# A change to a kernel

A Trainium2 kernel in raw Bass. Each change is traced through the code before it is run; then its result is given, and at the end why.

## The inputs

From the reference program:

~~~python
kernel_name = 'mk_xattn_ffn_d1_seqx_r2_c2380f'
_drawn_inputs = setup_inputs
def setup_inputs(seed: int=0):
    np.random.seed(seed)
    _w = jnp.asarray
    def _rec_inputs():
        import jax
        import jax.numpy as jnp
        _rk = jax.random.key(seed)
        x = -0.0003929 + 0.9999 * jax.random.normal(jax.random.fold_in(_rk, 1), (8, 512, 2048), jnp.float32)
        _lenS = 512 - jax.random.randint(jax.random.fold_in(_rk, 7), (8,), 0, max(1, 512 // 4) + 1, jnp.int32)
        _lenS2 = 512 - jax.random.randint(jax.random.fold_in(_rk, 8), (8,), 0, max(1, 512 // 4) + 1, jnp.int32)
        _ctx_4096P = jax.random.normal(jax.random.fold_in(_rk, 11), (8, 16, 2048), jnp.float32)
        _ctx_4096c = jax.random.dirichlet(jax.random.fold_in(_rk, 511), 0.3 * jnp.ones((16,), jnp.float32), (8, 512))
        _ctx_4096t = jnp.einsum('bsk,bkd->bsd', _ctx_4096c, _ctx_4096P)
        _ctx_4096t = _ctx_4096t * jax.lax.rsqrt(jnp.mean(jnp.square(_ctx_4096t)) + 1e-12) * 0.953939
        ctx_4096 = 2.81802e-05 + 1.00001 * (_ctx_4096t + 0.3 * jax.random.normal(jax.random.fold_in(_rk, 611), (8, 512, 2048), jnp.float32))
        return (x, ctx_4096)
    x, ctx_4096 = _rec_inputs()
    def _L0_xattn_setup():
        import jax, jax.numpy as jnp
        import numpy as np
        EMB_DIM = 256
        HEADS = 8
        key = jax.random.key(seed)
        kq, kk, kv = jax.random.split(key, 3)
        B, C, N = (8, EMB_DIM, 2048)
        q = jax.random.normal(kq, (B, C, N), dtype=jnp.float32)
        k = jax.random.normal(kk, (B, C, N), dtype=jnp.float32)
        v = jax.random.normal(kv, (B, C, N), dtype=jnp.float32)
        return {'q': q, 'k': k, 'v': v}
    _L0_xattn_all = _L0_xattn_setup()
    _L0_xattn_in = {k: v for k, v in _L0_xattn_all.items() if k in ()}
    del _L0_xattn_all
    def _L0_ffn_setup():
        import jax, jax.numpy as jnp
        import numpy as np
        LORA_SCALE = 16.0 / jnp.sqrt(16.0)
        TOP_K = 2
        key = jax.random.key(seed)
        k1, k2, k3, k4 = jax.random.split(key, 4)
        B_, S, D, O, E, R = (4, 1024, 2048, 2048, 4, 16)
        x = jax.random.normal(k1, (B_, S, D), dtype=jnp.float32)
        router_w = jax.random.normal(k2, (E, D), dtype=jnp.float32) * 0.02
        A = jax.random.normal(k3, (E, R, D), dtype=jnp.float32) * 0.02
        B = jax.random.normal(k4, (O,), dtype=jnp.float32)
        B = jax.random.normal(k4, (E, O, R), dtype=jnp.float32) * 0.02
        return {'x': x, 'router_w': router_w, 'A': A, 'B': B}
    _L0_ffn_all = _L0_ffn_setup()
    _L0_ffn_in = {k: v for k, v in _L0_ffn_all.items() if k in ('router_w', 'A', 'B')}
    del _L0_ffn_all
    return {'x': x, 'ctx_4096': ctx_4096, 'L0_ffn_router_w': _L0_ffn_in['router_w'], 'L0_ffn_A': _L0_ffn_in['A'], 'L0_ffn_B': _L0_ffn_in['B']}
def setup_inputs(seed=0):
    import zlib
    import numpy as np
    out = dict(_drawn_inputs(seed))
    spreads = {}
    factors = {}
    for name, (base, spread) in spreads.items():
        noise = np.random.default_rng([zlib.crc32(name.encode()), seed]).standard_normal(out[name].shape)
        drawn = base * np.exp(spread * noise) if base else spread * noise
        out[name] = jnp.asarray(drawn.astype(out[name].dtype))
    for name, factor in factors.items():
        out[name] = (out[name] * factor).astype(out[name].dtype)
    return out
~~~

## The kernel

This version passes the check below.

~~~python
from contextlib import ExitStack
import concourse.bass as bass
from concourse import mybir
P = 128
ALU = mybir.AluOpType
ACT = mybir.ActivationFunctionType
AX = mybir.AxisListType
F32 = mybir.dt.float32
F32R = mybir.dt.float32r
BF16 = mybir.dt.bfloat16
EPS = 1e-5
LORA_SCALE = 4.0
G = 4
CH = 4
NCH = G * CH
DH = 64
E = 4
R = 16
ER = E * R
NQ = ER + E + 1
COL_SUM = ER + E
COL_SQ = 72
COL_BEATS = 74
COL_RANK = COL_BEATS + 2 * E * E
COL_GREC = COL_RANK + E
COL_GSCALE = COL_GREC + 2
COL_MID = COL_GSCALE + 2
VW = P + 2
C_IDENT = 0
C_ONES = P
C_ORDER = 2 * P
C_HALF = 2 * P + 2 * E * E
C_WIDTH = C_HALF + 2
def after(eng, sem, value):
    if value > 0:
        eng.wait_ge(sem, value)
def xattn_lora_moe_kernel(nc, x, xt, ctxt, wt, bt, consts, out):
    N = x.shape[-1]
    NT = x.shape[0] * x.shape[1] // P
    NP = NT // 2
    W = N // G
    H2 = N // 2
    assert W == CH * P and N == NCH * P and P == 2 * DH and NT % 2 == 0
    x_rows = x.rearrange("b c n -> (b c) n")
    FIRST = -8
    LAST = 4 * (NT - 1) + 29
    with ExitStack() as stack:
        def sb(name, shape, dt=F32):
            return stack.enter_context(nc.sbuf_tensor(name, shape, dt))
        def bank(name, shape=(P, 512)):
            return stack.enter_context(nc.psum_tensor(name, list(shape), F32))
        def sem(name):
            return stack.enter_context(nc.semaphore(name))
        ctx_sb = sb("ctx_sb", [P, 4, NCH // 2, VW, 2])
        ek_sb = sb("ek_sb", [P, 2, NCH, P])
        x_sb = sb("x_sb", [P, 4, N])
        y_sb = sb("y_sb", [P, 8, NCH, P])
        attnT = sb("attnT", [P, 4, W])
        sq_a = sb("sq_a", [P, 2, H2])
        sq_b = sb("sq_b", [P, H2])
        sq_sum = sb("sq_sum", [P, 2, P])
        junk = sb("junk", [P, N], BF16)
        max_n = sb("max_n", [P, 2, P])
        kmax = sb("kmax", [P, 2])
        kmax_row = sb("kmax_row", [P, 2, P])
        kv_sb = sb("kv_sb", [P, 2, DH + 2])
        rden = sb("rden", [P, 2, CH])
        rz = sb("rz", [P, 2])
        x_sum = sb("x_sum", [P, 4])
        negmean1 = sb("negmean1", [P, 4])
        x_sq = sb("x_sq", [P, 4])
        var1e = sb("var1e", [P, 4])
        rstd1 = sb("rstd1", [P, 4])
        nbias1 = sb("nbias1", [P, 4])
        negmean2 = sb("negmean2", [P, 2])
        ex2 = sb("ex2", [P, 2])
        mean_sq = sb("mean_sq", [P, 2])
        var2e = sb("var2e", [P, 2])
        rstd2 = sb("rstd2", [P, 2])
        logits = sb("logits", [P, 2, E])
        lmax = sb("lmax", [P, 2])
        below_max = sb("below_max", [P, 2, E])
        beats_m = sb("beats_m", [P, 2, E, 2 * E])
        gexp = sb("gexp", [P, 2, E])
        gsel = sb("gsel", [P, 2, E])
        gsum = sb("gsum", [P, 2])
        gates = sb("gates", [P, 2, E])
        mid = sb("mid", [P, 2, 2 * ER])
        midT = sb("midT", [P, 2, 2 * P], F32R)
        cst = sb("cst", [P, C_WIDTH])
        w_sb = sb("w_sb", [P, NCH, NQ])
        w_mean = sb("w_mean", [P, ER + E])
        b_hi = sb("b_hi", [P, N], F32R)
        b_lo = sb("b_lo", [P, N], F32R)
        ident = cst[:, C_IDENT:C_IDENT + P]
        ones = cst[:, C_ONES:C_ONES + P]
        order_mask = cst[:, C_ORDER:C_ORDER + 2 * E * E]
        minus_half = cst[:, C_HALF:C_HALF + 1]
        b_rows = sq_a[:].rearrange("p h n -> p (h n)")
        kv_ps = [bank("kv_ps0"), bank("kv_ps1")]
        raw_ps = [bank("raw_ps0", (P, 2, 256)), bank("raw_ps1", (P, 2, 256))]
        num_ps = bank("num_ps", (P, 2, 512))
        delta_ps = bank("delta_ps")
        turn_ps = bank("turn_ps")
        ctx_landed = [sem(f"ctx_landed{i}") for i in range(4)]
        x_landed = [sem(f"x_landed{i}") for i in range(4)]
        y_landed = [sem(f"y_landed{i}") for i in range(8)]
        out_stored = [sem(f"out_stored{i}") for i in range(8)]
        last_stored = sem("last_stored")
        cst_landed = sem("cst_landed")
        w_landed = sem("w_landed")
        b_landed = sem("b_landed")
        maxT_done = sem("maxT_done")
        kmaxT_done = sem("kmaxT_done")
        kv_done = sem("kv_done")
        num_done = sem("num_done")
        raw_done = sem("raw_done")
        sq_done = sem("sq_done")
        sq_halved = sem("sq_halved")
        sq_folded = sem("sq_folded")
        sq_summed = sem("sq_summed")
        midT_done = sem("midT_done")
        delta_done = sem("delta_done")
        w_summed = sem("w_summed")
        tables_loaded = sem("tables_loaded")
        row_made = sem("row_made")
        x_summed = sem("x_summed")
        x_squared = sem("x_squared")
        ek_made = sem("ek_made")
        q_made = sem("q_made")
        sq_made = sem("sq_made")
        kv_copied = sem("kv_copied")
        gexp_made = sem("gexp_made")
        hi_made = sem("hi_made")
        w_mean_made = sem("w_mean_made")
        b_hi_made = sem("b_hi_made")
        max_made = sem("max_made")
        kmax_made = sem("kmax_made")
        negmean1_made = sem("negmean1_made")
        var1e_made = sem("var1e_made")
        nbias1_made = sem("nbias1_made")
        rz_made = sem("rz_made")
        rden_made = sem("rden_made")
        attn_made = sem("attn_made")
        out_made = sem("out_made")
        b_lo_made = sem("b_lo_made")
        negmean2_made = sem("negmean2_made")
        ex2_made = sem("ex2_made")
        w_centred = sem("w_centred")
        logits_made = sem("logits_made")
        lmax_made = sem("lmax_made")
        below_made = sem("below_made")
        beats_made = sem("beats_made")
        beats_masked = sem("beats_masked")
        rank_made = sem("rank_made")
        gsel_made = sem("gsel_made")
        gsum_made = sem("gsum_made")
        grec_made = sem("grec_made")
        gscale_made = sem("gscale_made")
        gates_made = sem("gates_made")
        mid_made = sem("mid_made")
        lo_made = sem("lo_made")
        kv_ones_made = sem("kv_ones_made")
        shifted = sem("shifted")
        x1_made = sem("x1_made")
        rstd1_made = sem("rstd1_made")
        mean_sq_made = sem("mean_sq_made")
        var2e_made = sem("var2e_made")
        rstd2_made = sem("rstd2_made")
        def tile_at(q, offset):
            t, g = divmod(q - offset, 4)
            return (t, g) if 0 <= t < NT else (None, g)
        def pair_at(q, offset):
            p, r = divmod(q - 4 - offset, 8)
            return p if r == 0 and 0 <= p < NP else None
        def delta_at(q):
            p, i = divmod(q - 21, 8)
            return (p, i) if 0 <= p < NP else (None, i)
        def chunks(g):
            return slice(g * CH, (g + 1) * CH)
        def cols(g):
            return slice(g * W, (g + 1) * W)
        def pair_slots(p):
            return slice(2 * (p % 4), 2 * (p % 4) + 2)
        block = stack.enter_context(nc.Block())
        @block.sync
        def _(sp):
            PIECES = 2
            CP = NCH // 2 // PIECES
            XW = N // PIECES
            YC = NCH // PIECES
            def load_ctx(t, k):
                c = slice(k * CP, (k + 1) * CP)
                sp.dma_start(ctx_sb[:, t % 4, c, :, :].rearrange("p a c b -> p a (c b)"),
                             ctxt[t][:, c, :, :].rearrange("p a c b -> p a (c b)")).then_inc(ctx_landed[t % 4], 16)
            def load_x(t, k):
                c = slice(k * XW, (k + 1) * XW)
                sp.dma_start(x_sb[:, t % 4, c], x_rows[t * P:(t + 1) * P, c]).then_inc(x_landed[t % 4], 16)
            def load_y(t, k):
                c = slice(k * YC, (k + 1) * YC)
                sp.dma_start(y_sb[:, t % 8, c, :], xt[t][:, c, :]).then_inc(y_landed[t % 8], 16)
            def store(t, k):
                c = slice(k * YC, (k + 1) * YC)
                sp.dma_start(out[t, :, c, :].rearrange("p j c -> p (j c)"),
                             y_sb[:, t % 8, c, :].rearrange("p j c -> p (j c)")).then_inc(out_stored[t % 8], 16)
            def store_last(i):
                c = slice(2 * i, 2 * i + 2)
                sp.dma_start(out[NT - 2:NT, :, c, :].rearrange("t p j c -> p t (j c)"),
                             y_sb[:, pair_slots(NP - 1), c, :].rearrange("p t j c -> p t (j c)")
                             ).then_inc(last_stored, 16)
            def whole(load, t):
                for k in range(PIECES):
                    load(t, k)
            def quarters_done(q, offset):
                return min(q - offset + 1, 4 * NT)
            sp.dma_start(cst[:], consts).then_inc(cst_landed, 16)
            whole(load_ctx, 0)
            whole(load_x, 0)
            whole(load_ctx, 1)
            sp.dma_start(w_sb[:], wt).then_inc(w_landed, 16)
            whole(load_x, 1)
            whole(load_ctx, 2)
            whole(load_y, 0)
            sp.dma_start(b_rows, bt).then_inc(b_landed, 16)
            whole(load_y, 1)
            whole(load_x, 2)
            whole(load_ctx, 3)
            STEP = 4 // PIECES
            for q in range(0, 4 * NT + 28, STEP):
                last = q + STEP - 1
                p, r = divmod(q - 26, 8)
                if 0 <= p < NP - 1:
                    t, k = 2 * p + r // STEP % 2, r // (2 * STEP)
                    after(sp, raw_done, quarters_done(q - 1, 7))
                    sp.wait_ge(out_made, 8 * p + 8 // PIECES * (k + 1))
                    store(t, k)
                t, r = divmod(q + 10, 4)
                if 3 <= t < NT:
                    after(sp, num_done, 4 * (t - 4) + r + STEP)
                    load_x(t, r // STEP)
                t, r = divmod(q, 4)
                if 2 <= t < NT:
                    after(sp, raw_done, quarters_done(q, 7))
                    if t >= 8:
                        sp.wait_ge(out_stored[t % 8], 16 * PIECES * (t // 8))
                    load_y(t, r // STEP)
                t, r = divmod(q + 16, 4)
                if t < NT:
                    sp.wait_ge(kv_done, 4 * (t - 4) + r + STEP)
                    load_ctx(t, r // STEP)
            for i in range(8):
                sp.wait_ge(out_made, 8 * (NP - 1) + i + 1)
                store_last(i)
            for k in range(8):
                uses = len(range(k, NT - 2, 8))
                sp.wait_ge(out_stored[k], 16 * PIECES * uses)
            sp.wait_ge(last_stored, 16 * 8)
        @block.gpsimd
        def _(pool):
            def shift(t, g):
                if t is None:
                    return
                if g == 0:
                    pool.wait_ge(row_made, t + 1)
                after(pool, kv_done, 4 * (t - 2) + g + 1)
                pool.tensor_tensor(ek_sb[:, t % 2, chunks(g), :].rearrange("p (a b) c -> p a b c", b=2),
                                   ctx_sb[:, t % 4, 2 * g:2 * g + 2, 1:P + 1, :].rearrange("p a c b -> p a b c"),
                                   kmax_row[:, t % 2, :].unsqueeze(1).unsqueeze(1).to_broadcast([P, 2, 2, P]),
                                   ALU.subtract).then_inc(shifted, 1)
            def add_x(t, g):
                if t is None:
                    return
                if g == 0:
                    pool.wait_ge(y_landed[t % 8], 32 * (t // 8 + 1))
                pool.wait_ge(attn_made, 4 * t + g + 1)
                y = y_sb[:, t % 8, chunks(g), :].rearrange("p j c -> p (j c)")
                pool.tensor_tensor(y, attnT[:, g, :], y, ALU.add).then_inc(x1_made, 1)
            def root1(q):
                t, g = tile_at(q, 0)
                if t is None or g:
                    return
                i = t % 4
                pool.wait_ge(var1e_made, t + 1)
                pool.tensor_tensor(rstd1[:, i:i + 1], var1e[:, i:i + 1], minus_half, ALU.pow).then_inc(rstd1_made, 1)
            def root2(q):
                p = pair_at(q, 13)
                if p is None:
                    return
                pool.wait_ge(negmean2_made, p + 1)
                pool.tensor_tensor(mean_sq[:], negmean2[:], negmean2[:], ALU.mult).then_inc(mean_sq_made, 1)
                pool.wait_ge(ex2_made, p + 1)
                pool.wait_ge(mean_sq_made, p + 1)
                pool.tensor_tensor(var2e[:], ex2[:], mean_sq[:], ALU.subtract).then_inc(var2e_made, 1)
                pool.wait_ge(var2e_made, p + 1)
                pool.tensor_tensor(rstd2[:], var2e[:], minus_half.to_broadcast([P, 2]),
                                   ALU.pow).then_inc(rstd2_made, 1)
            pool.memset(kv_sb[:], 1.0).then_inc(kv_ones_made, 1)
            pool.wait_ge(cst_landed, 16)
            for q in range(FIRST, LAST + 1):
                root1(q)
                shift(*tile_at(q, -3))
                root2(q)
                add_x(*tile_at(q, 5))
        @block.tensor
        def _(pe):
            def turn_max(q):
                t, g = tile_at(q, -4)
                if t is None or g:
                    return
                pe.wait_ge(max_made, 4 * t + 4)
                after(pe, row_made, t)
                pe.transpose(turn_ps[:, 0:P], max_n[:, t % 2, :], ident).then_inc(maxT_done, 1)
            def spread_kmax(q):
                t, g = tile_at(q, -3)
                if t is None or g:
                    return
                pe.wait_ge(kmax_made, t + 1)
                pe.transpose(turn_ps[:, P:2 * P], kmax[:, t % 2:t % 2 + 1].to_broadcast([P, P]),
                             ident).then_inc(kmaxT_done, 1)
            def kv(t, g):
                if t is None:
                    return
                if g == 0:
                    after(pe, kv_copied, t - 1)
                    after(pe, sq_summed, min(t - 2, NT))
                if g % 2 == 0:
                    pe.wait_ge(ek_made, 2 * t + g // 2 + 1)
                for j in range(g * CH, (g + 1) * CH):
                    for h in range(2):
                        d = slice(h * DH, (h + 1) * DH)
                        v = slice(h * (DH + 1), (h + 1) * (DH + 1))
                        mm = pe.matmul(kv_ps[t % 2][d, h:h + DH + 1], ek_sb[:, t % 2, j, d],
                                       ctx_sb[:, t % 4, j // 2, v, j % 2],
                                       start=(j == 0), stop=(j == NCH - 1), skip_group_check=True)
                mm.then_inc(kv_done, 1)
            def numerator(t, g):
                if t is None:
                    return
                if g == 0:
                    pe.wait_ge(kv_copied, t + 1)
                if g % 2 == 0:
                    pe.wait_ge(q_made, 2 * t + g // 2 + 1)
                after(pe, attn_made, 4 * t + g)
                for j in range(CH):
                    c = g * CH + j
                    for h in range(2):
                        d = slice(h * DH, (h + 1) * DH)
                        for half in range(2):
                            n = slice(half * DH, (half + 1) * DH)
                            mm = pe.matmul(num_ps[n, h, j * (DH + 1):(j + 1) * (DH + 1)],
                                           x_sb[d, t % 4, c * P + half * DH:c * P + (half + 1) * DH],
                                           kv_sb[d, t % 2, 0:DH + 1], start=True, stop=True, skip_group_check=True)
                mm.then_inc(num_done, 1)
            def project(t, g):
                if t is None:
                    return
                p, odd = divmod(t, 2)
                if g == 0:
                    after(pe, lo_made, p - 1)
                    if t == 0:
                        pe.wait_ge(w_centred, 1)
                pe.wait_ge(x1_made, 4 * t + g + 1)
                for j in range(g * CH, (g + 1) * CH):
                    for half in range(2):
                        c = slice(half * DH, (half + 1) * DH)
                        mm = pe.matmul(raw_ps[p % 2][c, odd, 0:NQ], y_sb[:, t % 8, j, c], w_sb[:, j, :],
                                       start=(odd == 0 and j == 0), stop=(j == NCH - 1), skip_group_check=True)
                mm.then_inc(raw_done, 1)
            def fold_squares(q):
                t, g = tile_at(q, 10)
                if t is None or g:
                    return
                pe.wait_ge(sq_halved, t + 1)
                after(pe, kv_copied, min(t + 2, NT))
                for k in range(2):
                    for s in range(4):
                        at = (4 * k + s) * P
                        mm = pe.matmul(kv_ps[(t + 1) % 2][32 * s:32 * s + 32, 2 * P:3 * P], ones[:, 0:32],
                                       sq_b[:, at:at + P], start=(k == 0), stop=(k == 1), skip_group_check=True)
                mm.then_inc(sq_folded, 1)
            def sum_squares(q):
                t, g = tile_at(q, 12)
                if t is None or g:
                    return
                p, odd = divmod(t, 2)
                pe.wait_ge(sq_summed, t + 1)
                pe.matmul(raw_ps[p % 2][:, odd, COL_SQ:COL_SQ + 2], sq_sum[:, t % 2, :], ones[:, 0:2],
                          start=False, stop=True, skip_group_check=True).then_inc(sq_done, 1)
            def turn_mid(q):
                p = pair_at(q, 15)
                if p is None:
                    return
                pe.wait_ge(mid_made, 2 * p + 2)
                for d in range(2):
                    pe.transpose(raw_ps[p % 2][:, d, COL_MID:COL_MID + P], mid[:, d, :], ident).then_inc(midT_done, 1)
            def delta(p, i):
                if p is None:
                    return
                if i == 0:
                    pe.wait_ge(lo_made, p + 1)
                    if p == 0:
                        pe.wait_ge(b_hi_made, 1)
                        pe.wait_ge(b_lo_made, 4)
                after(pe, out_made, 8 * p + i)
                for k in range(2):
                    j = 2 * i + k
                    to = delta_ps[:, k * 2 * P:(k + 1) * 2 * P]
                    pe.matmul(to, b_hi[:, j * P:(j + 1) * P], midT[:, p % 2, :], start=True, stop=False)
                    mm = pe.matmul(to, b_lo[:, j * P:(j + 1) * P], midT[:, p % 2, :], start=False, stop=True)
                mm.then_inc(delta_done, 1)
            def sum_w():
                pe.wait_ge(w_landed, 16)
                for j in range(NCH):
                    mm = pe.matmul(raw_ps[1][:, 0, 0:NQ], ones, w_sb[:, j, :], start=(j == 0), stop=(j == NCH - 1))
                mm.then_inc(w_summed, 1)
            pe.wait_ge(cst_landed, 16)
            for _ in range(40):
                pe.transpose(raw_ps[0][:, 0, 0:P], ident, ident)
            for q in range(FIRST, LAST + 1):
                delta(*delta_at(q))
                turn_max(q)
                spread_kmax(q)
                sum_squares(q)
                if q == 1:
                    sum_w()
                numerator(*tile_at(q, 5))
                kv(*tile_at(q, 0))
                project(*tile_at(q, 7))
                fold_squares(q)
                turn_mid(q)
        @block.scalar
        def _(act):
            def spread_row(t):
                if not 0 <= t < NT:
                    return
                act.wait_ge(kmaxT_done, t + 1)
                after(act, shifted, 4 * (t - 1))
                act.activation(kmax_row[:, t % 2, :], turn_ps[:, P:2 * P], ACT.Copy).then_inc(row_made, 1)
            def sum_x(t):
                if not 0 <= t < NT:
                    return
                act.wait_ge(x_landed[t % 4], 32 * (t // 4 + 1))
                after(act, x_squared, t)
                act.activation(junk[:], x_sb[:, t % 4, :], ACT.Copy,
                               accum_out=x_sum[:, t % 4:t % 4 + 1]).then_inc(x_summed, 1)
            def square_x(t):
                if not 0 <= t < NT:
                    return
                act.wait_ge(negmean1_made, t + 1)
                act.activation(junk[:], x_sb[:, t % 4, :], ACT.Square, bias=negmean1[:, t % 4:t % 4 + 1],
                               accum_out=x_sq[:, t % 4:t % 4 + 1]).then_inc(x_squared, 1)
            def keys(t, h):
                if not 0 <= t < NT:
                    return
                act.wait_ge(shifted, 4 * t + 2 * h + 2)
                k = ek_sb[:, t % 2, 8 * h:8 * h + 8, :].rearrange("p j c -> p (j c)")
                act.activation(k, k, ACT.Exp).then_inc(ek_made, 1)
            def queries(t, h):
                if not 0 <= t < NT:
                    return
                act.wait_ge(nbias1_made, t + 1)
                half = x_sb[:, t % 4, h * H2:(h + 1) * H2]
                act.activation(half, half, ACT.Exp, bias=nbias1[:, t % 4:t % 4 + 1],
                               scale=rstd1[:, t % 4:t % 4 + 1]).then_inc(q_made, 1)
            def square_x1(t, h):
                if not 0 <= t < NT:
                    return
                act.wait_ge(x1_made, 4 * t + 2 * h + 2)
                after(act, sq_folded, t if h else t - 1)
                if t == 0 and h == 0:
                    act.wait_ge(b_lo_made, 4)
                to = sq_b[:] if h else sq_a[:, t % 2, :]
                act.activation(to, y_sb[:, t % 8, 8 * h:8 * h + 8, :].rearrange("p j c -> p (j c)"),
                               ACT.Square).then_inc(sq_made, 1)
            def copy_kv(t):
                if not 0 <= t < NT:
                    return
                act.wait_ge(rz_made, 2 * t + 2)
                after(act, num_done, 4 * (t - 1))
                if t == 0:
                    act.wait_ge(kv_ones_made, 1)
                act.activation(kv_sb[:, t % 2, 0:DH], kv_ps[t % 2][:, 1:DH + 1], ACT.Copy,
                               scale=rz[:, t % 2:t % 2 + 1]).then_inc(kv_copied, 1)
            def copy_squares(t):
                if not 0 <= t < NT:
                    return
                act.wait_ge(sq_folded, t + 1)
                after(act, sq_done, t - 1)
                act.activation(sq_sum[:, t % 2, :], kv_ps[(t + 1) % 2][:, 2 * P:3 * P], ACT.Copy,
                               scale=1.0 / 32.0).then_inc(sq_summed, 1)
            def gate_exp(q):
                p = pair_at(q, 14)
                if p is None:
                    return
                act.wait_ge(rstd2_made, p + 1)
                act.wait_ge(below_made, p + 1)
                for d in range(2):
                    act.activation(gexp[:, d, :], below_max[:, d, :], ACT.Exp,
                                   scale=rstd2[:, d:d + 1]).then_inc(gexp_made, 1)
            def mid_high(q):
                p = pair_at(q, 16)
                if p is None:
                    return
                act.wait_ge(midT_done, 2 * p + 2)
                after(act, delta_done, 8 * (p - 1))
                act.activation(midT[:, p % 2, :].rearrange("p (d c) -> p d c", d=2),
                               raw_ps[p % 2][:, :, COL_MID:COL_MID + P], ACT.Copy).then_inc(hi_made, 1)
            act.wait_ge(cst_landed, 16)
            act.activation(junk[:, 0:P], ident, ACT.Exp).then_inc(tables_loaded, 1)
            act.wait_ge(tables_loaded, 1)
            for q in range(FIRST, LAST + 1):
                T, r = divmod(q, 4)
                if r == 0:
                    mid_high(q)
                    square_x1(T - 2, 0)
                    copy_kv(T - 1)
                    sum_x(T + 1)
                if r == 1:
                    spread_row(T + 1)
                    keys(T, 1)
                    square_x1(T - 2, 1)
                    queries(T - 1, 1)
                if r == 2:
                    gate_exp(q)
                    square_x(T + 1)
                if r == 3:
                    copy_squares(T - 2)
                    keys(T + 1, 0)
                    queries(T, 0)
                if q == 2:
                    act.wait_ge(w_summed, 1)
                    act.activation(w_mean[:], raw_ps[1][:, 0, 0:ER + E], ACT.Copy,
                                   scale=1.0 / N).then_inc(w_mean_made, 1)
                if q == 0:
                    act.wait_ge(b_landed, 16)
                    act.activation(b_hi[:], b_rows, ACT.Copy).then_inc(b_hi_made, 1)
        @block.vector
        def _(dve):
            def max_part(t, g):
                if t is None:
                    return
                if g == 0:
                    dve.wait_ge(ctx_landed[t % 4], 32 * (t // 4 + 1))
                    after(dve, maxT_done, t - 1)
                c = slice(g * 32, (g + 1) * 32)
                dve.tensor_reduce(max_n[:, t % 2, c], ctx_sb[:, t % 4, :, 1 + g * 32:33 + g * 32, :].rearrange("p a c b -> p c a b"), AX.XY,
                                  ALU.max).then_inc(max_made, 1)
            def max_whole(q):
                t, g = tile_at(q, -4)
                if t is None or g:
                    return
                dve.wait_ge(maxT_done, t + 1)
                after(dve, kmaxT_done, t - 1)
                dve.tensor_reduce(kmax[:, t % 2:t % 2 + 1], turn_ps[:, 0:P], AX.X, ALU.max).then_inc(kmax_made, 1)
            def ln1_mean(q):
                t, g = tile_at(q, -3)
                if t is None or g:
                    return
                dve.wait_ge(x_summed, t + 1)
                dve.tensor_scalar(negmean1[:, t % 4:t % 4 + 1], x_sum[:, t % 4:t % 4 + 1], -1.0 / N, None,
                                  ALU.mult).then_inc(negmean1_made, 1)
            def ln1_var(q):
                t, g = tile_at(q, -1)
                if t is None or g:
                    return
                dve.wait_ge(x_squared, t + 1)
                dve.tensor_scalar(var1e[:, t % 4:t % 4 + 1], x_sq[:, t % 4:t % 4 + 1], 1.0 / N, EPS, ALU.mult,
                                  ALU.add).then_inc(var1e_made, 1)
            def ln1_bias(q):
                t, g = tile_at(q, 1)
                if t is None or g:
                    return
                i = t % 4
                dve.wait_ge(rstd1_made, t + 1)
                dve.tensor_scalar(nbias1[:, i:i + 1], negmean1[:, i:i + 1], rstd1[:, i:i + 1], None,
                                  ALU.mult).then_inc(nbias1_made, 1)
            def halve_squares(q):
                t, g = tile_at(q, 10)
                if t is None or g:
                    return
                dve.wait_ge(sq_made, 2 * t + 2)
                dve.tensor_tensor(sq_b[:], sq_b[:], sq_a[:, t % 2, :], ALU.add).then_inc(sq_halved, 1)
            def kv_recip(q):
                t, g = tile_at(q, 4)
                if t is None or g:
                    return
                dve.wait_ge(kv_done, 4 * t + 4)
                after(dve, kv_copied, t - 1)
                for h in range(2):
                    d = slice(h * DH, (h + 1) * DH)
                    den = h * (DH + 1)
                    dve.reciprocal(rz[d, t % 2:t % 2 + 1], kv_ps[t % 2][d, den:den + 1]).then_inc(rz_made, 1)
            heads = num_ps[:, :, 0:4 * (DH + 1)].rearrange("p b (k w) -> p b k w", w=DH + 1)
            def normalise(t, g):
                if t is None:
                    return
                dve.wait_ge(num_done, 4 * t + g + 1)
                dve.reciprocal(rden[:], heads[:, :, :, DH]).then_inc(rden_made, 1)
                dve.wait_ge(rden_made, 4 * t + g + 1)
                after(dve, x1_made, 4 * (t - 1) + g + 1)
                dve.tensor_tensor(attnT[:, g, :].rearrange("p (k b d) -> p b k d", b=2, d=DH),
                                  heads[:, :, :, 0:DH], rden[:].unsqueeze(3).to_broadcast([P, 2, CH, DH]),
                                  ALU.mult).then_inc(attn_made, 1)
            def add_delta(p, i):
                if p is None:
                    return
                dve.wait_ge(delta_done, 8 * p + i + 1)
                y = y_sb[:, pair_slots(p), 2 * i:2 * i + 2, :]
                dve.tensor_tensor(y, delta_ps[:].rearrange("p (j t c) -> p t j c", j=2, t=2), y,
                                  ALU.add).then_inc(out_made, 1)
            def gate_centre(p):
                raw = raw_ps[p % 2]
                dve.wait_ge(raw_done, 8 * p + 8)
                dve.wait_ge(sq_done, 2 * p + 2)
                dve.tensor_scalar(negmean2[:], raw[:, :, COL_SUM], -1.0 / N, None, ALU.mult).then_inc(negmean2_made, 1)
                dve.tensor_scalar(ex2[:], raw[:, :, COL_SQ], 1.0 / N, EPS, ALU.mult, ALU.add).then_inc(ex2_made, 1)
            def gate_logits(p):
                lg = raw_ps[p % 2][:, :, ER:ER + E]
                dve.wait_ge(raw_done, 8 * p + 8)
                dve.tensor_copy(logits[:], lg).then_inc(logits_made, 1)
                dve.tensor_reduce(lmax[:], lg, AX.X, ALU.max).then_inc(lmax_made, 1)
            def gate_below(p):
                dve.wait_ge(lmax_made, p + 1)
                dve.tensor_tensor(below_max[:], raw_ps[p % 2][:, :, ER:ER + E],
                                  lmax[:].unsqueeze(2).to_broadcast([P, 2, E]), ALU.subtract).then_inc(below_made, 1)
            def centre_weights():
                dve.wait_ge(w_mean_made, 1)
                w = w_sb[:, :, 0:ER + E]
                dve.tensor_tensor(w, w, w_mean[:].unsqueeze(1).to_broadcast([P, NCH, ER + E]),
                                  ALU.subtract).then_inc(w_centred, 1)
            def beats(p):
                return raw_ps[p % 2][:, :, COL_BEATS:COL_BEATS + 2 * E * E].rearrange("p t (i j) -> p t i j", i=E)
            def gate_beats(p, part):
                dve.wait_ge(logits_made, p + 1)
                them = raw_ps[p % 2][:, :, ER:ER + E].unsqueeze(2).to_broadcast([P, 2, E, E])
                it = logits[:].unsqueeze(3).to_broadcast([P, 2, E, E])
                dve.tensor_tensor(beats(p)[:, :, :, part * E:(part + 1) * E], them, it,
                                  ALU.is_ge if part else ALU.is_gt).then_inc(beats_made, 1)
            def gate_mask(p):
                dve.wait_ge(beats_made, 2 * p + 2)
                dve.tensor_tensor(beats_m[:].rearrange("p t i j -> p t (i j)"),
                                  raw_ps[p % 2][:, :, COL_BEATS:COL_BEATS + 2 * E * E],
                                  order_mask.unsqueeze(1).to_broadcast([P, 2, 2 * E * E]),
                                  ALU.mult).then_inc(beats_masked, 1)
            def rank(p):
                return raw_ps[p % 2][:, :, COL_RANK:COL_RANK + E]
            def gate_rank(p):
                dve.wait_ge(beats_masked, p + 1)
                dve.tensor_reduce(rank(p), beats_m[:], AX.X, ALU.add).then_inc(rank_made, 1)
            def gate_select(p):
                dve.wait_ge(rank_made, p + 1)
                dve.wait_ge(gexp_made, 2 * p + 2)
                dve.scalar_tensor_tensor(out=gsel[:], in0=rank(p), scalar=2.0, in1=gexp[:], op0=ALU.is_lt,
                                         op1=ALU.mult).then_inc(gsel_made, 1)
            def gate_sum(p):
                dve.wait_ge(gsel_made, p + 1)
                dve.tensor_reduce(gsum[:], gsel[:], AX.X, ALU.add).then_inc(gsum_made, 1)
            def gate_scale(p):
                grec = raw_ps[p % 2][:, :, COL_GREC]
                gscale = raw_ps[p % 2][:, :, COL_GSCALE]
                dve.wait_ge(gsum_made, p + 1)
                dve.reciprocal(grec, gsum[:]).then_inc(grec_made, 1)
                dve.wait_ge(grec_made, p + 1)
                dve.scalar_tensor_tensor(out=gscale, in0=grec, scalar=LORA_SCALE, in1=rstd2[:], op0=ALU.mult,
                                         op1=ALU.mult).then_inc(gscale_made, 1)
                dve.wait_ge(gscale_made, p + 1)
                dve.tensor_tensor(gates[:], gscale.unsqueeze(2).to_broadcast([P, 2, E]), gsel[:],
                                  ALU.mult).then_inc(gates_made, 1)
            def gate_mid(p):
                dve.wait_ge(gates_made, p + 1)
                after(dve, midT_done, 2 * p)
                for d in range(2):
                    dve.tensor_tensor(
                        mid[:, d, :].rearrange("p (k e r) -> p k e r", k=2, e=E),
                        raw_ps[p % 2][:, d, 0:ER].rearrange("p (e r) -> p e r", e=E).unsqueeze(1)
                        .to_broadcast([P, 2, E, R]),
                        gates[:, d, :].unsqueeze(1).unsqueeze(3).to_broadcast([P, 2, E, R]),
                        ALU.mult).then_inc(mid_made, 1)
            def mid_low(q):
                p = pair_at(q, 16)
                if p is None:
                    return
                dve.wait_ge(hi_made, p + 1)
                rows = slice(ER, 2 * ER)
                low = midT[rows, p % 2, :].rearrange("p (d c) -> p d c", d=2)
                dve.tensor_tensor(low, raw_ps[p % 2][rows, :, COL_MID:COL_MID + P], low.bitcast(F32),
                                  ALU.subtract).then_inc(lo_made, 1)
            for q in range(FIRST, LAST + 1):
                early = q < 0
                if early:
                    max_whole(q)
                a, b, c = pair_at(q, 13), pair_at(q, 14), pair_at(q, 15)
                if b is not None:
                    gate_beats(b, 0)
                if c is not None:
                    gate_mid(c)
                max_part(*tile_at(q, -8))
                halve_squares(q)
                kv_recip(q)
                if a is not None:
                    gate_centre(a)
                if b is not None:
                    gate_beats(b, 1)
                    gate_mask(b)
                if not early:
                    max_whole(q)
                mid_low(q)
                add_delta(*delta_at(q))
                if a is not None:
                    gate_logits(a)
                if b is not None:
                    gate_rank(b)
                normalise(*tile_at(q, 5))
                if a is not None:
                    gate_below(a)
                if b is not None:
                    gate_select(b)
                    gate_sum(b)
                    gate_scale(b)
                ln1_mean(q)
                ln1_var(q)
                ln1_bias(q)
                if q == 4:
                    centre_weights()
                if 0 <= q < 4:
                    if q == 0:
                        dve.wait_ge(b_hi_made, 1)
                    dve.tensor_tensor(b_lo[:, cols(q)], b_rows[:, cols(q)], b_hi[:, cols(q)].bitcast(F32),
                                      ALU.subtract).then_inc(b_lo_made, 1)
_INS = ["x", "ctx_4096", "L0_ffn_router_w", "L0_ffn_A", "L0_ffn_B"]
def _layout(x, ctx, router_w, A, B):
    import numpy as np
    nb, c, n = x.shape
    nt = nb * c // P
    def turned(a):
        return np.asarray(a).reshape(nt, P, NCH, P).transpose(0, 3, 2, 1)
    ctxt = np.ones((nt, P, NCH // 2, VW, 2), np.float32)
    ctxt[..., 1:P + 1, :] = turned(ctx).reshape(nt, P, NCH // 2, 2, P).transpose(0, 1, 2, 4, 3)
    wt = np.ones((P, NCH, NQ), np.float32)
    wt[..., 0:ER] = np.asarray(A).reshape(ER, NCH, P).transpose(2, 1, 0)
    wt[..., ER:ER + E] = np.asarray(router_w).reshape(E, NCH, P).transpose(2, 1, 0)
    b = np.asarray(B).transpose(0, 2, 1).reshape(ER, n)
    bt = np.concatenate([b, b], axis=0)
    consts = np.zeros((P, C_WIDTH), np.float32)
    consts[:, C_IDENT:C_IDENT + P] = np.eye(P, dtype=np.float32)
    consts[:, C_ONES:C_ONES + P] = 1.0
    order = np.zeros((E, 2 * E), np.float32)
    for e in range(E):
        order[e, e + 1:E] = 1.0
        order[e, E:E + e] = 1.0
    consts[:, C_ORDER:C_ORDER + 2 * E * E] = order.reshape(-1)
    consts[:, C_HALF:C_HALF + 2] = -0.5
    return {"x": x, "xt": turned(x), "ctxt": ctxt, "wt": wt, "bt": bt, "consts": consts}
def kernel(**inputs):
    import numpy as np
    import concourse.bacc as _bacc
    from concourse import mybir as _mybir
    from concourse.bass_utils import run_bass_kernel_spmd as _run
    nc = _bacc.Bacc("TRN2", target_bir_lowering=False, num_devices=1)
    laid = _layout(*[np.ascontiguousarray(inputs[name]) for name in _INS])
    arrays, args = {}, []
    for name, a in laid.items():
        a = np.ascontiguousarray(a)
        arrays[f"in_{name}_dram"] = a
        args.append(nc.dram_tensor(f"in_{name}_dram", a.shape, _mybir.dt.from_np(a.dtype), kind="ExternalInput").ap())
    shape = laid["xt"].shape
    args.append(nc.dram_tensor("out_0_dram", shape, _mybir.dt.float32, kind="ExternalOutput").ap())
    xattn_lora_moe_kernel(nc, *args)
    r = _run(nc, [arrays], core_ids=[0])
    turned = np.asarray(r.results[0]["out_0_dram"]).reshape(shape)
    return np.ascontiguousarray(turned.transpose(0, 3, 2, 1)).reshape(inputs["x"].shape)
~~~

## The check

Each version is built for the chip and then run in the instruction-level simulator with its race detector on. The run must end, and the outputs must be finite and agree with the reference within bounds. A version can fail by a data race, a semaphore race, a deadlock, NaN or inf, wrong values, a read of memory that it has not written, or a refusal by the build. The simulator fills memory that was never written with NaN and refuses most reads of bytes that still belong to an earlier tile.

## Change 1, to the kernel above

~~~diff
--- before.py
+++ after.py
@@ -66,6 +66,8 @@
         kv_sb = sb("kv_sb", [P, 2, DH + 2])
         rden = sb("rden", [P, 2, CH])
         rz = sb("rz", [P, 2])
+        bn_parts = sb("bn_parts", [P, 4, G, 6])
+        bn_out = sb("bn_out", [P, 4, 2])
         x_sum = sb("x_sum", [P, 4])
         negmean1 = sb("negmean1", [P, 4])
         x_sq = sb("x_sq", [P, 4])
@@ -100,8 +102,8 @@
         kv_ps = [bank("kv_ps0"), bank("kv_ps1")]
         raw_ps = [bank("raw_ps0", (P, 2, 256)), bank("raw_ps1", (P, 2, 256))]
         num_ps = bank("num_ps", (P, 2, 512))
-        delta_ps = bank("delta_ps")
-        turn_ps = bank("turn_ps")
+        delta_ps = [bank("delta_ps0"), bank("delta_ps1")]
+        max_ps = num_ps[:, 0, 3 * P:4 * P]
         ctx_landed = [sem(f"ctx_landed{i}") for i in range(4)]
         x_landed = [sem(f"x_landed{i}") for i in range(4)]
         y_landed = [sem(f"y_landed{i}") for i in range(8)]
@@ -116,7 +118,6 @@
         num_done = sem("num_done")
         raw_done = sem("raw_done")
         sq_done = sem("sq_done")
-        sq_halved = sem("sq_halved")
         sq_folded = sem("sq_folded")
         sq_summed = sem("sq_summed")
         midT_done = sem("midT_done")
@@ -136,6 +137,8 @@
         b_hi_made = sem("b_hi_made")
         max_made = sem("max_made")
         kmax_made = sem("kmax_made")
+        bn_parts_made = sem("bn_parts_made")
+        bn_made = sem("bn_made")
         negmean1_made = sem("negmean1_made")
         var1e_made = sem("var1e_made")
         nbias1_made = sem("nbias1_made")
@@ -228,7 +231,7 @@
             STEP = 4 // PIECES
             for q in range(0, 4 * NT + 28, STEP):
                 last = q + STEP - 1
-                p, r = divmod(q - 26, 8)
+                p, r = divmod(q - 24, 8)
                 if 0 <= p < NP - 1:
                     t, k = 2 * p + r // STEP % 2, r // (2 * STEP)
                     after(sp, raw_done, quarters_done(q - 1, 7))
@@ -308,14 +311,15 @@
                 if t is None or g:
                     return
                 pe.wait_ge(max_made, 4 * t + 4)
-                after(pe, row_made, t)
-                pe.transpose(turn_ps[:, 0:P], max_n[:, t % 2, :], ident).then_inc(maxT_done, 1)
+                after(pe, attn_made, 4 * (t - 3) + 3)
+                pe.transpose(max_ps, max_n[:, t % 2, :], ident).then_inc(maxT_done, 1)
             def spread_kmax(q):
                 t, g = tile_at(q, -3)
                 if t is None or g:
                     return
                 pe.wait_ge(kmax_made, t + 1)
-                pe.transpose(turn_ps[:, P:2 * P], kmax[:, t % 2:t % 2 + 1].to_broadcast([P, P]),
+                after(pe, kv_copied, t - 1)
+                pe.transpose(kv_ps[t % 2][:, P:2 * P], kmax[:, t % 2:t % 2 + 1].to_broadcast([P, P]),
                              ident).then_inc(kmaxT_done, 1)
             def kv(t, g):
                 if t is None:
@@ -338,6 +342,7 @@
                     return
                 if g == 0:
                     pe.wait_ge(kv_copied, t + 1)
+                    pe.wait_ge(kmax_made, min(t + 3, NT))
                 if g % 2 == 0:
                     pe.wait_ge(q_made, 2 * t + g // 2 + 1)
                 after(pe, attn_made, 4 * t + g)
@@ -370,13 +375,15 @@
                 t, g = tile_at(q, 10)
                 if t is None or g:
                     return
-                pe.wait_ge(sq_halved, t + 1)
+                pe.wait_ge(sq_made, 2 * t + 2)
                 after(pe, kv_copied, min(t + 2, NT))
-                for k in range(2):
+                after(pe, row_made, min(t + 4, NT))
+                for k in range(NCH // 4):
                     for s in range(4):
-                        at = (4 * k + s) * P
+                        sq = sq_b if k >= 2 else sq_a[:, t % 2, :]
+                        at = (4 * k + s) % 8 * P
                         mm = pe.matmul(kv_ps[(t + 1) % 2][32 * s:32 * s + 32, 2 * P:3 * P], ones[:, 0:32],
-                                       sq_b[:, at:at + P], start=(k == 0), stop=(k == 1), skip_group_check=True)
+                                       sq[:, at:at + P], start=(k == 0), stop=(k == 3), skip_group_check=True)
                 mm.then_inc(sq_folded, 1)
             def sum_squares(q):
                 t, g = tile_at(q, 12)
@@ -401,10 +408,10 @@
                     if p == 0:
                         pe.wait_ge(b_hi_made, 1)
                         pe.wait_ge(b_lo_made, 4)
-                after(pe, out_made, 8 * p + i)
+                after(pe, out_made, 8 * p + i - 1)
                 for k in range(2):
                     j = 2 * i + k
-                    to = delta_ps[:, k * 2 * P:(k + 1) * 2 * P]
+                    to = delta_ps[i % 2][:, k * 2 * P:(k + 1) * 2 * P]
                     pe.matmul(to, b_hi[:, j * P:(j + 1) * P], midT[:, p % 2, :], start=True, stop=False)
                     mm = pe.matmul(to, b_lo[:, j * P:(j + 1) * P], midT[:, p % 2, :], start=False, stop=True)
                 mm.then_inc(delta_done, 1)
@@ -419,11 +426,11 @@
             for q in range(FIRST, LAST + 1):
                 delta(*delta_at(q))
                 turn_max(q)
-                spread_kmax(q)
                 sum_squares(q)
                 if q == 1:
                     sum_w()
                 numerator(*tile_at(q, 5))
+                spread_kmax(q)
                 kv(*tile_at(q, 0))
                 project(*tile_at(q, 7))
                 fold_squares(q)
@@ -435,18 +442,18 @@
                     return
                 act.wait_ge(kmaxT_done, t + 1)
                 after(act, shifted, 4 * (t - 1))
-                act.activation(kmax_row[:, t % 2, :], turn_ps[:, P:2 * P], ACT.Copy).then_inc(row_made, 1)
+                act.activation(kmax_row[:, t % 2, :], kv_ps[t % 2][:, P:2 * P], ACT.Copy).then_inc(row_made, 1)
             def sum_x(t):
-                if not 0 <= t < NT:
+                if not 0 <= t < NT or t % 2 == 0:
                     return
                 act.wait_ge(x_landed[t % 4], 32 * (t // 4 + 1))
-                after(act, x_squared, t)
+                after(act, x_squared, t // 2)
                 act.activation(junk[:], x_sb[:, t % 4, :], ACT.Copy,
                                accum_out=x_sum[:, t % 4:t % 4 + 1]).then_inc(x_summed, 1)
             def square_x(t):
-                if not 0 <= t < NT:
-                    return
-                act.wait_ge(negmean1_made, t + 1)
+                if not 0 <= t < NT or t % 2 == 0:
+                    return
+                act.wait_ge(negmean1_made, t // 2 + 1)
                 act.activation(junk[:], x_sb[:, t % 4, :], ACT.Square, bias=negmean1[:, t % 4:t % 4 + 1],
                                accum_out=x_sq[:, t % 4:t % 4 + 1]).then_inc(x_squared, 1)
             def keys(t, h):
@@ -516,8 +523,8 @@
                     copy_kv(T - 1)
                     sum_x(T + 1)
                 if r == 1:
+                    keys(T, 1)
                     spread_row(T + 1)
-                    keys(T, 1)
                     square_x1(T - 2, 1)
                     queries(T - 1, 1)
                 if r == 2:
@@ -550,36 +557,48 @@
                 if t is None or g:
                     return
                 dve.wait_ge(maxT_done, t + 1)
+                after(dve, num_done, 4 * (t - 3) + 4)
                 after(dve, kmaxT_done, t - 1)
-                dve.tensor_reduce(kmax[:, t % 2:t % 2 + 1], turn_ps[:, 0:P], AX.X, ALU.max).then_inc(kmax_made, 1)
+                dve.tensor_reduce(kmax[:, t % 2:t % 2 + 1], max_ps, AX.X, ALU.max).then_inc(kmax_made, 1)
+            def bn_part(t, g):
+                if t is None or t % 2:
+                    return
+                if g == 0:
+                    dve.wait_ge(x_landed[t % 4], 32 * (t // 4 + 1))
+                dve.bn_stats(bn_parts[:, t % 4, g, :], x_sb[:, t % 4, cols(g)]).then_inc(bn_parts_made, 1)
             def ln1_mean(q):
                 t, g = tile_at(q, -3)
-                if t is None or g:
-                    return
-                dve.wait_ge(x_summed, t + 1)
+                if t is None or g or t % 2 == 0:
+                    return
+                dve.wait_ge(x_summed, t // 2 + 1)
                 dve.tensor_scalar(negmean1[:, t % 4:t % 4 + 1], x_sum[:, t % 4:t % 4 + 1], -1.0 / N, None,
                                   ALU.mult).then_inc(negmean1_made, 1)
             def ln1_var(q):
                 t, g = tile_at(q, -1)
                 if t is None or g:
                     return
-                dve.wait_ge(x_squared, t + 1)
-                dve.tensor_scalar(var1e[:, t % 4:t % 4 + 1], x_sq[:, t % 4:t % 4 + 1], 1.0 / N, EPS, ALU.mult,
-                                  ALU.add).then_inc(var1e_made, 1)
+                i = t % 4
+                if t % 2:
+                    dve.wait_ge(x_squared, t // 2 + 1)
+                    dve.tensor_scalar(var1e[:, i:i + 1], x_sq[:, i:i + 1], 1.0 / N, EPS, ALU.mult,
+                                      ALU.add).then_inc(var1e_made, 1)
+                else:
+                    dve.wait_ge(bn_parts_made, 2 * t + 4)
+                    dve.bn_aggr(bn_out[:, i, :], bn_parts[:, i, :, :].rearrange("p g s -> p (g s)")).then_inc(bn_made, 1)
+                    dve.wait_ge(bn_made, t // 2 + 1)
+                    dve.tensor_scalar(var1e[:, i:i + 1], bn_out[:, i, 1:2], EPS, None, ALU.add).then_inc(var1e_made, 1)
             def ln1_bias(q):
                 t, g = tile_at(q, 1)
                 if t is None or g:
                     return
                 i = t % 4
                 dve.wait_ge(rstd1_made, t + 1)
-                dve.tensor_scalar(nbias1[:, i:i + 1], negmean1[:, i:i + 1], rstd1[:, i:i + 1], None,
-                                  ALU.mult).then_inc(nbias1_made, 1)
-            def halve_squares(q):
-                t, g = tile_at(q, 10)
-                if t is None or g:
-                    return
-                dve.wait_ge(sq_made, 2 * t + 2)
-                dve.tensor_tensor(sq_b[:], sq_b[:], sq_a[:, t % 2, :], ALU.add).then_inc(sq_halved, 1)
+                if t % 2:
+                    dve.tensor_scalar(nbias1[:, i:i + 1], negmean1[:, i:i + 1], rstd1[:, i:i + 1], None,
+                                      ALU.mult).then_inc(nbias1_made, 1)
+                else:
+                    dve.tensor_scalar(nbias1[:, i:i + 1], bn_out[:, i, 0:1], rstd1[:, i:i + 1], -1.0, ALU.mult,
+                                      ALU.mult).then_inc(nbias1_made, 1)
             def kv_recip(q):
                 t, g = tile_at(q, 4)
                 if t is None or g:
@@ -606,7 +625,7 @@
                     return
                 dve.wait_ge(delta_done, 8 * p + i + 1)
                 y = y_sb[:, pair_slots(p), 2 * i:2 * i + 2, :]
-                dve.tensor_tensor(y, delta_ps[:].rearrange("p (j t c) -> p t j c", j=2, t=2), y,
+                dve.tensor_tensor(y, delta_ps[i % 2][:].rearrange("p (j t c) -> p t j c", j=2, t=2), y,
                                   ALU.add).then_inc(out_made, 1)
             def gate_centre(p):
                 raw = raw_ps[p % 2]
@@ -695,21 +714,21 @@
                 if c is not None:
                     gate_mid(c)
                 max_part(*tile_at(q, -8))
-                halve_squares(q)
                 kv_recip(q)
                 if a is not None:
                     gate_centre(a)
                 if b is not None:
                     gate_beats(b, 1)
                     gate_mask(b)
-                if not early:
-                    max_whole(q)
                 mid_low(q)
+                bn_part(*tile_at(q, -5))
                 add_delta(*delta_at(q))
                 if a is not None:
                     gate_logits(a)
                 if b is not None:
                     gate_rank(b)
+                if not early:
+                    max_whole(q)
                 normalise(*tile_at(q, 5))
                 if a is not None:
                     gate_below(a)
~~~

### Trace

1. Hunks in order.
 - `bn_parts` and `bn_out` are new SBUF tensors.
 - `delta_ps` becomes two banks. `turn_ps` goes, and `max_ps` is columns 384..511 of `num_ps` bank 0.
 - `sq_halved` goes. `bn_parts_made` and `bn_made` are new.
 - Stores move from offset 26 to 24.
 - `turn_max` writes `max_ps` with an `attn_made` wait. `spread_kmax` writes `kv_ps[t % 2][:, P:2P]` with a `kv_copied` wait and is issued after `numerator`.
 - `numerator` gains a `kmax_made` wait.
 - `fold_squares` reads `sq_a` and `sq_b` in 16 matmuls and waits on `sq_made` and `row_made`.
 - `delta` alternates banks and waits for `8p+i-1`.
 - ACT: the row is read from `kv_ps`, `sum_x` and `square_x` run for odd tiles only, and `keys` comes before `spread_row`.
 - DVE: `bn_part` and `bn_aggr` serve even tiles, `halve_squares` goes, and `max_whole` moves later.

2. Sizes, with NT=32 and NP=16. PSUM: kv 2, raw 2, num 2, delta 2 make exactly 8 banks. SBUF: the old tensors add up to about 202,064 B per partition. The growth is 384+32 B, giving 202,480 against about 208 KiB, so it fits.

3. `max_ps` against DVE reads of bank `num_ps[:,0]`. `turn_max(t)` runs at q=4t-4. PE has by then issued numerators up to index q-6 = 4t-10. Is that quarter still being read? The wait `attn_made >= 4(t-3)+3 = 4t-9` covers index 4t-10. For t=3 (q=8) this is 3, covering indices 0..2. For t=31 it is 115, covering index 114.

4. After the transpose, PE issues numerator index 4t-9 into the same bank. Could DVE read `max_ps` during it? `after(dve, num_done, 4 * (t - 3) + 4)` requires 4t-8 quarters, which includes index 4t-9. The next numerator, index 4t-8, is g=0 of tile t-2 and waits `kmax_made >= min((t-2)+3, NT) = t+1`, so DVE's read is over. For t=2, numerator(0,0) at q=5 waits for 3, covering tiles 0..2. At t'=30 the minimum gives 32, which is reachable. Bank exclusion holds both ways.

5. Does `turn_max(t)` overwrite `max_ps` before tile t-1 is reduced, with `row_made` gone? `spread_kmax(t-1)` at q=4t-7 already waited `kmax_made >= t` on PE. Each numerator is a single `start=True` matmul, so the transpose clearing bits of the bank loses no partial sum.

6. `spread_kmax(t)` at q=4t-3 in `kv_ps[t%2]`. Earlier bank users include kv(t-2), ended at q=4t-5; its DVE reciprocal and ACT copy, covered by `kv_copied >= t-1` (the copy waits `rz_made`); and fold(t-5), whose ACT read is covered because `sum_squares(t-5)` at q=4t-8 waited `sq_summed >= t-4`. Is an accumulation open in that bank? kv(t-1) runs during 4t-4..4t-1 in the other bank. The Trainium skill says a start flag clears a whole bank's bits in the written quadrants, but only in that bank, so kv(t-1) keeps its bits.

7. ACT reads the row from `kv_ps[t%2]`. Which PE write comes next there? fold(t-3) at q=4t-2 waits `row_made >= min(t+1, NT)`, which is this row. For t=1 or 2 no fold exists. kv(t) then waits `ek_made >= 2t+1`, from keys, after `shifted`, which waits `row_made`. For t=28..31 in the fold the minimum is 32, merely stricter or exact.

8. Fold arithmetic: k=0,1 read `sq_a` at offsets (4k+s)*128. k=2,3 read `sq_b` at (4k+s)%8*128, that is 0..7 blocks again. Stripe s sums four chunks with start at k=0 and stop at k=3, in its own 32-partition quadrant. The later scale of 1/32 with 128 ones gives the total over 16 chunks. WAR: `square_x1(t,0)` waits `sq_folded >= t-1`, covering slot user t-2. The h=1 write waits for t. Both still suffice with PE as the reader.

9. Removing `halve_squares` removes DVE's `sq_made` wait. Does `add_delta` then overwrite `y_sb` while ACT squares it? `gate_centre` on DVE waits `sq_done >= 2p+2`, following `sq_summed`, `sq_folded` and `sq_made`. Still ordered.

10. Delta banks: with n=8p+i, bank n%2 was last read by addition n-2. `out_made >= n-1` means additions 0..n-2 are complete. Pair crossings keep parity, since 8 is even.

11. Even tiles: `bn_part(t,g)` runs at q=4t-5+g, with `x_landed` waited at g=0. `bn_aggr` at q=4t-1 waits 2t+4: t=0 gives 4, t=2 gives 8, t=30 gives 64, matching four per even tile. `bn_made >= t//2+1` precedes the variance read. The bias is mean*rstd*(-1), the same sign as before. Pieces are 512 wide with equal counts; the Trainium skill does not say the operand limits of these two instructions. The flattened [P, 24] input and [P, 2] output match the six-value layout used here.

12. ACT `queries` overwrites x for even tiles without its own landing wait. `nbias1_made` follows `bn_parts_made` for all four reads and `x_landed`, so both RAW and WAR close. Slot reuse of `nbias1` (tile t-4) is ordered because DVE's normalise waited `num_done`, after `q_made`.

13. Odd counters: t=1 gives `x_squared` 0, `negmean1_made` 1, `x_squared` 1 on DVE. t=31 gives 15, 16, 16. There are 16 odd tiles, so all are reached. Even slots of `x_sum` and `negmean1` are never read.

14. Deadlock search. At q=4T+1, PE's numerator needs `kmax_made` from DVE step 4T and `q_made` from ACT step 4T-1, then the spread runs. ACT's `keys(T,1)` needs `shifted` 4T+4 from Pool step 4T, then takes the row. Fold at 4T+2 needs that row from step 4T+1. On DVE step 4t-4, `max_whole` needs PE's numerator of the same step, whose `attn_made` comes from the previous step. `mid_low` ahead of it needs ACT's `mid_high`, first in its step. No backward edge appears.

15. Stores: at q=8p+24 the wait is `out_made` 8p+4, produced at DVE step 8p+24 and covering chunks 0..7; at 8p+28 it is 8p+8. x loads finish issuing at SP step 4t-8, before `bn_part` at 4t-5. For `load_y(t)` the store of t-8 was issued by step 4t-4. Order holds, and the last store at q=142 is inside the range of 156.

16. Weighing: the riskiest new access is `max_ps` sharing a bank with the numerator, closed by `pe.wait_ge(kmax_made, min(t + 3, NT))` and the `num_done` wait. The row in `kv_ps` is closed by the `row_made` wait. The residual doubt is operand rules for the statistics instructions. The forecast is a pass.

Verdict before the run: it passes the check (chance of passing: 87 in 100).

### Result

The version passed the check.

## Why change 1 passed

A near version failed with a data race:

~~~text
PsumBankConflict: PSUM bank conflict (core 0): DVE READ(kv_ps0) and the earlier PE WRITE(kv_ps0) both use PSUM bank 0, partitions 0-31, and nothing orders them: the earlier instruction is PE instruction #93 and engine DVE is only synchronized with PE instructions through #92.
Prior Instruction I-1525 :  PE Matmult wait:S[row_made]>=2 out=[dt.float32@kv_ps0_set+128:[[512, 128], [1, 128]]] in=[dt.float32@cst_set:[[290, 128], [1, 128]], dt.float32@max_n_set:[[256, 128], [1, 128]]] start_tensor_calc=True stop_tensor_calc=True is_transpose=True tile_size=(128, 128) tile_position=(0, 0)  update:S[maxT_done]++1
[cut]
~~~

From that version to this one (the hunks that bear on the fault; 5 others are left out):

~~~diff
--- before.py
+++ after.py
@@ -104,6 +104,5 @@
         num_ps = bank("num_ps", (P, 2, 512))
         delta_ps = [bank("delta_ps0"), bank("delta_ps1")]
-        MAX_T = slice(P, 2 * P)
-        KMAX_T = slice(3 * P, 4 * P)
+        max_ps = num_ps[:, 0, 3 * P:4 * P]
         ctx_landed = [sem(f"ctx_landed{i}") for i in range(4)]
         x_landed = [sem(f"x_landed{i}") for i in range(4)]
@@ -313,6 +312,6 @@
                     return
                 pe.wait_ge(max_made, 4 * t + 4)
-                after(pe, row_made, t)
-                pe.transpose(kv_ps[t % 2][:, MAX_T], max_n[:, t % 2, :], ident).then_inc(maxT_done, 1)
+                after(pe, attn_made, 4 * (t - 3) + 3)
+                pe.transpose(max_ps, max_n[:, t % 2, :], ident).then_inc(maxT_done, 1)
             def spread_kmax(q):
                 t, g = tile_at(q, -3)
@@ -320,5 +319,6 @@
                     return
                 pe.wait_ge(kmax_made, t + 1)
-                pe.transpose(kv_ps[t % 2][:, KMAX_T], kmax[:, t % 2:t % 2 + 1].to_broadcast([P, P]),
+                after(pe, kv_copied, t - 1)
+                pe.transpose(kv_ps[t % 2][:, P:2 * P], kmax[:, t % 2:t % 2 + 1].to_broadcast([P, P]),
                              ident).then_inc(kmaxT_done, 1)
             def kv(t, g):
@@ -343,4 +343,5 @@
                 if g == 0:
                     pe.wait_ge(kv_copied, t + 1)
+                    pe.wait_ge(kmax_made, min(t + 3, NT))
                 if g % 2 == 0:
                     pe.wait_ge(q_made, 2 * t + g // 2 + 1)
@@ -425,9 +427,9 @@
                 delta(*delta_at(q))
                 turn_max(q)
-                spread_kmax(q)
                 sum_squares(q)
                 if q == 1:
                     sum_w()
                 numerator(*tile_at(q, 5))
+                spread_kmax(q)
                 kv(*tile_at(q, 0))
                 project(*tile_at(q, 7))
@@ -556,6 +558,7 @@
                     return
                 dve.wait_ge(maxT_done, t + 1)
+                after(dve, num_done, 4 * (t - 3) + 4)
                 after(dve, kmaxT_done, t - 1)
-                dve.tensor_reduce(kmax[:, t % 2:t % 2 + 1], kv_ps[t % 2][:, MAX_T], AX.X, ALU.max).then_inc(kmax_made, 1)
+                dve.tensor_reduce(kmax[:, t % 2:t % 2 + 1], max_ps, AX.X, ALU.max).then_inc(kmax_made, 1)
             def bn_part(t, g):
                 if t is None or t % 2:
~~~

The weakest place is the shared PSUM bank. The near version transposed `max_n` into `kv_ps[t % 2][:, MAX_T]`, guarded by `after(pe, row_made, t)`. Its message shows that write into `kv_ps0` waiting on `row_made` >= 2, so t=2, issued at q=4 right after `kv(0, 3)`. The DVE read is not named. It is likely `kv_recip(0)`, which waits only on `kv_done`, so DVE knows PE "through #92" while the transpose is #93. Different columns do not help. The message conflicts on bank and partitions, and the Trainium skill's PSUM page gives the same rule by bank and quadrant.

In this version the max transpose goes to `max_ps` in a `num_ps` bank. `after(pe, attn_made, 4 * (t - 3) + 3)` puts it after DVE's last read there. `after(dve, num_done, 4 * (t - 3) + 4)` puts DVE's reduce after the one numerator quarter that PE issues next. `pe.wait_ge(kmax_made, min(t + 3, NT))` holds the following quarter until the reduce is done.

The row transpose still uses `kv_ps[t % 2]`, but now has `after(pe, kv_copied, t - 1)`. `copy_kv` waits `rz_made`, so both the DVE reciprocals and the ACT copy of tile t-2 are over. The chip itself was not run.

The trace in hindsight. The forecast was right. Steps 3, 4 and 6 decided it: the `attn_made`, `num_done` and `kmax_made` waits in the `num_ps` bank, and `kv_copied` before the row transpose. Recounted at t=3, they give 3 quarters normalised, 4 quarters written and `kmax_made` >= 4 before numerator(1, 0).

Step 5 has one false count, "Each numerator is a single `start=True` matmul". A quarter issues 4*2*2 = 16 matmuls, each with `start=True, stop=True`. Its conclusion stands, since none accumulates.

Step 11 left the operand limits of `bn_stats` and `bn_aggr` open. The pass settles that build and simulator accept 512-wide parts and the flattened [P, 24] input.

To carry over. When a scratch PSUM tile moves into a bank that other work uses, list every engine's reads and writes of that whole bank around the new write, whatever their columns, and find a wait for each neighbour on another engine in both directions.
